# A change to a kernel

A Trainium2 kernel in raw Bass. Each change is traced through the code before it is run; then its result is given, and at the end why.

## The inputs

From the reference program:

~~~python
kernel_name = 'mk_adaln_d1_jaxref_r8_e18a4b'
~~~

The reference program's inputs, by name, type and shape:

~~~text
L0_attn_x: float32 [2, 1024, 256]
L0_attn_Wq: float32 [256, 256]
L0_attn_Wk: float32 [256, 256]
L0_attn_Wv: float32 [256, 256]
L0_attn_Wg1: float32 [256, 16]
L0_attn_Wg2: float32 [16, 256]
L0_attn_bg2: float32 [256]
L0_attn_Wgate: float32 [256, 256]
L0_attn_norm_w: float32 [16]
L0_attn_Wo: float32 [256, 256]
L0_ffn_gate_w: float32 [8, 256]
L0_ffn_expert_fc1: float32 [8, 176, 256]
L0_ffn_expert_fc2: float32 [8, 176, 256]
L0_ffn_expert_proj: float32 [8, 256, 176]
L0_ffn_shared_fc1: float32 [704, 256]
L0_ffn_shared_fc2: float32 [704, 256]
L0_ffn_shared_proj: float32 [256, 704]
L0_ffn_shared_gate_w: float32 [1, 256]
L0_c: float32 [2, 256]
L0_wmod: float32 [256, 1536]
~~~

## The kernel

This version passes the check below. Parts that the changes do not touch are left out, as marked.

~~~python
from contextlib import ExitStack
import concourse.bass as bass
from concourse import mybir
F32 = mybir.dt.float32
U32 = mybir.dt.uint32
I32 = mybir.dt.int32
ALU = mybir.AluOpType
ACT = mybir.ActivationFunctionType
AX_X = mybir.AxisListType.X
P = 128
BATCH, SEQ, HID = 2, 1024, 256
HEADS, HEAD = 16, 16
# ... lines 13 to 16 left out
NE, TOPK, FE, FS = 8, 2, 176, 704
TOK = BATCH * SEQ
KC = HID // P
NTILE = TOK // P
BLK = 512
NBLK = TOK // BLK
BPB = SEQ // BLK
TPB = BLK // P
CPB = BLK // CHUNK
NPAIR = P // 32
FTS = (FS + P - 1) // P
# ... lines 28 to 39 left out
NTH = NTILE // 2
# ... lines 41 to 44 left out
NROUT = NE + 1
SCALE = HEAD ** -0.5
FTAIL = FS - (FTS - 1) * P
SH_F = [(f * P, min(P, FS - f * P)) for f in range(FTS)]
# ... lines 49 to 54 stand in the diff
    def put(kind, blk, j):
        units.append(((kind, blk, j), BANKS[kind, j]))
    def turn(*keys):
        for key in keys:
            units.append((key, (units[-1][1] + 1) % ring[-1]))
    def part(kind, blk, i):
        turn(*([("SD", blk, 0), ("SD", blk, 1)] if kind == "D" else [("SA", blk, i)] + [("SB", blk, i)][:i < FTS - 1]))
    def fill(s, place):
        for kind, blk, i in FILL.get((s, place), ()):
            part(kind, blk, i)
    for kind, j in (("XT", 0), ("XT", 1), ("LR", 0), ("Z", 0), ("Z", 1)):
        put(kind, 0, j)
    for s in range(NBLK):
# ... lines 68 to 77 left out
        for kind, j in (("K", 1), ("Q", 0), ("Q", 1), ("V", 1), ("KT", 0), ("KT", 1)):
            put(kind, s, j)
            if (kind, j) == ("K", 1) and h >= 0:
# ... lines 81 to 98 left out
    ring.append(4)
# ... lines 100 to 102 left out
    fill(NBLK, "ln")
    turn(("HT", NBLK - 1, 0), ("HT", NBLK - 1, 1))
    fill(NBLK, "transposed")
    turn(("RT", NBLK - 1, 0), ("RX", NBLK - 1, 0))
# ... lines 107 to 118 stand in the diff
FILL = {}
for slot_, place_, n_ in FILL_PLACES:
    FILL[slot_, place_] = SHARED_PARTS[:n_]
    del SHARED_PARTS[:n_]
UNITS = unit_order()
TURN = {key: n for n, (key, _) in enumerate(UNITS)}
BANK_OF = dict(UNITS)
LAST_IN_BANK = {key: next((k for k, w in reversed(UNITS[:n]) if w == at), None) for n, (key, at) in enumerate(UNITS)}
def free_dims(ap, dims):
    return bass.AP(ap.tensor, ap.offset, [list(ap.ap[0])] + [list(d) for d in dims])
def adaln_moe(nc, x, cT, wmod, wq, wk, wv, wg1, wg2, bg2, wgate, norm_w, wo,
              router, e_up, e_down, s_up, s_down, out):
    with ExitStack() as ctx:
# ... lines 132 to 137 left out
        xs_dram = nc.dram_tensor("xs_sorted", (XS_ROWS, HX), F32, kind="Internal").ap()
        mod_dram = nc.dram_tensor("mod_rows", (BATCH, 4 * HID), F32, kind="Internal").ap()
        ys_dram = nc.dram_tensor("ys_tokens", (TOPK * TOK, HID), F32, kind="Internal").ap()
        work = [ps("work0", [P, 512]), ps("work1", [P, 512])]
        at_ps = [ps(f"at_ps{j}", [P, 512]) for j in range(NPAIR)]
        o_ps = [ps("o_even", [P, 512]), ps("o_odd", [P, 512])]
        x_sb = sb("x_sb", [P, NTILE, HID])
        xn = sb("xn", [P, TPB, HID])
        xn2 = sb("xn2", [P, TPB, HID])
        h2tok = sb("h2tok", [P, NTILE, HX])
# ... lines 148 to 158 left out
        hs = sb("hs", [P, FTS, BLK])
        arena = sb("arena", [P, 12288])
        taken = [0]
        def part(n):
            taken[0] += n
            assert taken[0] <= 12288
            return arena[:, taken[0] - n:taken[0]]
        qeo = part(KC * BLK * 2).rearrange("p (g c h l) -> p g c h l", g=KC, c=CPB, h=2)
        kh = part(KC * BLK).rearrange("p (g n) -> p g n", g=KC)
# ... lines 168 to 194 left out
        tmp = sb("tmp", [P, 2, HID])
# ... lines 196 to 222 left out
        sdn_sb = sb("sdn_sb", [P, FTS, HID])
# ... lines 224 to 278 left out
        unit_full, modr_full, nmr_ready, ld_modr = sem("unit_full"), sem("modr_full"), sem("nmr_ready"), sem("ld_modr")
        dve_step, act_step, pool_step = sem("dve_step"), sem("act_step"), sem("pool_step")
# ... lines 281 to 293 left out
        sq_ready, mln_done, rms_ready, m_ready, y_ready = (
            sem(n) for n in ("sq_ready", "mln_done", "rms_ready", "m_ready", "y_ready"))
# ... lines 296 to 298 left out
        silu_done, hs_ready, shev_done = sem("silu_done"), sem("hs_ready"), sem("shev_done")
        picked_ready, rank_full, rank_read, dlog_ready, pexp_ready, posu_ready, texp_ready = (
            sem(n) for n in ("picked_ready", "rank_full", "rank_read", "dlog_ready", "pexp_ready", "posu_ready",
# ... lines 302 to 312 left out
        comb_done, out_stored = sem("comb_done"), [sem(f"out_stored{i}") for i in range(TPB)]
        def released(key):
            kind, blk, j = key
            return {
# ... lines 317 to 326 left out
                "HT": [(h2T_ready, 2 * blk + j + 1)],
                "RT": [(rt_ready, blk + 1)],
                "RX": [(logit_ready, blk + 1)],
                "RK": [(rank_read, 2)],
                "SA": [(silu_done, FTS * blk + j + 1)] if j < FTS - 1 else [(hs_ready, FTS * blk + j + 1)],
                "SB": [(hs_ready, FTS * blk + j + 1)],
# ... lines 333 to 339 stand in the diff
            def __init__(self, eng, s):
                self.eng, self.s, self.n = eng, s, 0
            def did(self, ins):
# ... lines 343 to 345 left out
            def sync(self):
                self.eng.wait_ge(self.s, self.n)
        block = ctx.enter_context(nc.Block())
        @block.sync
        def _(sp):
            sp.dma_start(x_sb[:, 0:TPB, :], x[0:BLK, :].rearrange("(t p) c -> p t c", p=P)).then_inc(ld_x[0], 16)
# ... lines 352 to 366 left out
            for i in range(1, NBLK):
                sp.dma_start(x_sb[:, i * TPB:(i + 1) * TPB, :],
# ... lines 369 to 374 left out
            for k in range(KC):
                up_rows = s_up[k * P:(k + 1) * P, :].rearrange("p (a f) -> p a f", a=2)
                sp.dma_start(sup_sb[:, k, :, :], up_rows[:, :, 0:(FTS - 1) * P]).then_inc(ld_sh, 16)
                sp.dma_start(sup_tail[:, k, :].rearrange("p (a f) -> p a f", a=2),
                             up_rows[:, :, (FTS - 1) * P:FS]).then_inc(ld_sh, 16)
            sp.dma_start(sdn_sb[:, 0:FTS - 1, :],
                         s_down[0:(FTS - 1) * P, :].rearrange("(f p) n -> p f n", p=P)).then_inc(ld_sh, 16)
            for r in range(0, P, FTAIL):
                sp.dma_start(sdn_sb[r:r + FTAIL, FTS - 1, :], s_down[(FTS - 1) * P:FS, :]).then_inc(ld_sh, 16)
            sp.wait_ge(modf_ready, 1)
            for b in range(BATCH):
                for w, made in enumerate((mod_gain, mod_raw, mod_raw, mod_gain)):
# ... lines 387 to 411 left out
            sp.wait_ge(xs_ready, 16 * TOPK * NTILE)
# ... lines 413 to 425 left out
            for j, s in enumerate(ys_stored):
                sp.wait_ge(s, 16 * len(range(j, ETILES, 4)))
            for q in range(NBLK):
                for k in range(TOPK):
                    r0 = k * TOK + q * BLK
                    sp.dma_start(yin[:, q, k, :, :], ys_dram[r0:r0 + BLK, :].rearrange("(t p) c -> p t c", p=P)
                                 ).then_inc(ld_y[q], 16)
            for t in range(NTILE):
                sp.wait_ge(comb_done, t + 1)
                sp.dma_start(out[t * P:(t + 1) * P, :], x_sb[:, t, :]).then_inc(out_stored[t % TPB], 16)
            for s in out_stored:
                sp.wait_ge(s, 16 * (NTILE // TPB))
        @block.gpsimd
        def _(pool):
            g = nc.gpsimd
# ... lines 441 to 477 left out
            steps.did(g.iota(tok_i[:, :], [[P, NTILE]], base=-NOWHERE, channel_multiplier=1))
# ... lines 479 to 482 left out
            for b in range(BATCH):
                steps.did(g.memset(h2tok[:, b * (NTILE // BATCH):(b + 1) * (NTILE // BATCH), X_BATCH], float(b)))
# ... lines 485 to 580 left out
        def silu_up(act, a, blk, f):
            m = SH_F[f][1]
            if blk >= 1 and f == 0:
                wait_unit(act, ("SD", blk - 1, 1))
            wait_unit(act, ("SA", blk, f))
            if f < FTS - 1:
                a.activation(hs[0:m, f, :], bank(("SA", blk, f))[0:m, :], ACT.Silu).then_inc(silu_done, 1)
                return
            for jj in range(2):
                ins = a.activation(hs[jj * m:(jj + 1) * m, f, 0:BLK // 2],
                                   bank(("SA", blk, f))[0:m, jj * (BLK // 2):(jj + 1) * (BLK // 2)], ACT.Silu)
            ins.then_inc(silu_done, 1)
        @block.scalar
        def _(act):
# ... lines 595 to 606 left out
                steps.did(a.activation(lnv[:, which, :], mv[:, which, :, 1], ACT.Ln, bias=eps_c[:, 0:1]))
                steps.sync()
                a.activation(rstd[:, which, :], lnv[:, which, :], ACT.Exp, scale=-0.5).then_inc(ln_rstd[which], 1)
            rstd_of(0, 1, 0)
# ... lines 611 to 618 stand in the diff
                for k in range(KC):
                    wait_unit(act, ("HT", b, k))
                    a.activation(h2T_of[b][:, k, :], bank(("HT", b, k))[:, :], ACT.Copy).then_inc(h2T_ready, 1)
            def evac_router(b):
# ... lines 623 to 625 left out
                a.activation(rt_sb[:, :], bank(("RT", b, 0))[:, 0:P], ACT.Copy).then_inc(rt_ready, 1)
# ... lines 627 to 630 left out
            def evac_v(s, jj):
                wait_unit(act, ("V", s, jj))
                for t in range(2):
                    ins = a.activation(free_dims(vpad[:, 2 * jj + t, 0, 0:1], [[64, KC * NPAIR], [48, 2], [1, HEAD]]),
                                       bank(("V", s, jj))[:, t * HID:(t + 1) * HID]
                                       .rearrange("p (r h v) -> p r h v", h=2, v=HEAD), ACT.Copy)
                ins.then_inc(v_ready, 1)
            def evac_xT(s):
                row = s // BPB
                for k in range(KC):
                    wait_unit(act, ("XT", s, k))
                    a.activation(hT[:, k, :], bank(("XT", s, k))[:, :], ACT.Identity,
                                 bias=cols[:, 0, k, row:row + 1], scale=cols[:, 1, k, row:row + 1]).then_inc(ht_ready, 1)
            def x_rows(s):
                act.wait_ge(nmr_ready, s)
                for t in range(TPB):
                    ins = a.activation(xn[:, t, :], x_sb[:, s * TPB + t, :], ACT.Identity,
                                       bias=nmr[:, 0, t:t + 1], scale=rstd[:, 0, t:t + 1])
                ins.then_inc(xn_ready, 1)
            def evac_low_rank(s):
# ... lines 651 to 653 left out
                a.activation(tT[:, :], bank(("LR", s, 0))[:, :], ACT.Identity,
                             bias=lr_bias[:, 0:1]).then_inc(tt_ready, 1)
            def z_abs(s):
                for gr in range(KC):
                    wait_unit(act, ("Z", s, gr))
                    a.activation(za[:, gr, :], bank(("Z", s, gr))[:, :], ACT.Abs).then_inc(zabs_done, 1)
# ... lines 660 to 684 left out
            def out_rms(b):
                for e in range(2):
                    act.wait_ge(ms_full, 2 * b + e + 1)
                    a.activation(sq[:, e, :], at_ps[e][:, :], ACT.Ln, bias=eps_c[:, 0:1]).then_inc(mln_done, 1)
                for e in range(2):
                    act.wait_ge(mln_done, 2 * b + e + 1)
# ... lines 691 to 703 left out
            for s in range(NBLK + 1):
# ... lines 705 to 710 left out
                if s < NBLK:
                    if s >= 2:
                        act.wait_ge(m_ready, 2 * (s - 1))
                    for gr in range(KC):
                        wait_unit(act, ("G", s, gr))
                        a.activation(sg[:, s % 2, gr, :], bank(("G", s, gr))[:, :], ACT.Silu).then_inc(sg_ready, 1)
# ... lines 717 to 747 left out
                if FILL.get((s, "norm")):
                    silu_tables()
                    fill(s, "norm")
                if s < NBLK:
                    evac_v(s, 1)
                    for gr in range(KC):
                        wait_unit(act, ("KT", s, gr))
                        a.activation(ktok[:, :, gr, :], bank(("KT", s, gr))[:, :].rearrange("p (t c) -> p t c", t=TPB),
# ... lines 756 to 767 left out
            evac_router(NBLK - 1)
            exp_ln_tables()
            sgate_exp(NBLK - 1)
# ... lines 771 to 788 stand in the diff
            def copy_odd_rows(w, e):
                a.activation(tail_odd[CHUNK:CHUNK + FE1, w % 2, :], edn[0:FE1, 0, bass.ds(e, 1), :].rearrange("p a n -> p (a n)"),
                             ACT.Copy).then_inc(odd_ready, 1)
            def group(i0, q0, tiles=EGRP, first=False, last=False):
                act.load(ereg, texp_u[0:1, bass.ds(i0, EGRP)])
                e = [act.snap(r, min_val=0, max_val=NE - 1) for r in ereg]
                for u in range(tiles):
# ... lines 796 to 801 left out
                    if not (last and u + 2 >= tiles):
                        evac_rows(i0 + u + 2, u)
# ... lines 804 to 806 left out
            group(ESLOTS - EGRP, ESLOTS // 2 - XPAIRS, tiles=ETILES - ESLOTS + EGRP, last=True)
            for f in range(EARLY_UP, FTS):
                silu_up(act, a, NBLK - 1, f)
        def pick_experts(dve, v, steps, hf):
            tl = slice(hf * NTH, (hf + 1) * NTH)
# ... lines 812 to 823 left out
        def token_weights(dve, v, steps, hf):
            tl = slice(hf * NTH, (hf + 1) * NTH)
# ... lines 826 to 835 left out
        def copy_ranks(dve, v, hf, bank_):
            te = bank_[:, NTH * NE:2 * NTH * NE].rearrange("p (t e) -> p e t", t=NTH)
            v.tensor_copy(tot[hf], te).then_inc(rank_read, 1)
            v.tensor_copy(posf[hf], bank_[:, 0:NTH * NE].rearrange("p (t e) -> p t e", t=NTH)).then_inc(rank_read, 1)
        def positions(dve, v, steps, hf):
            dve.wait_ge(rank_read, 2 * hf + 2)
# ... lines 842 to 888 left out
        def _(dve):
# ... lines 890 to 899 left out
            def ln_rows(which, n, dst, tile0, last_sem):
# ... lines 901 to 904 left out
                for t in range(TPB):
                    ins = v.tensor_scalar(dst[:, t, :], x_sb[:, tile0 + t, :], rstd[:, which, t:t + 1],
# ... lines 907 to 918 left out
            modc = bank(("MODC", 0, 0))[:, 0:4 * BATCH].rearrange("p (w k b) -> p w k b", w=2, k=KC)
# ... lines 920 to 940 left out
            def mult_up(blk, f):
                m = SH_F[f][1]
                dve.wait_ge(silu_done, FTS * blk + f + 1)
                if f < FTS - 1:
                    wait_unit(dve, ("SB", blk, f))
                    v.tensor_tensor(hs[:, f, :], bank(("SB", blk, f))[:, :], hs[:, f, :], ALU.mult).then_inc(hs_ready, 1)
                    return
                for jj in range(2):
                    h = hs[jj * m:(jj + 1) * m, f, 0:BLK // 2]
                    ins = v.tensor_tensor(h, bank(("SA", blk, f))[m:2 * m, jj * (BLK // 2):(jj + 1) * (BLK // 2)], h, ALU.mult)
                ins.then_inc(hs_ready, 1)
            def scale_sdn():
                wait_unit(dve, ("SD", NBLK - 2, 1))
                steps.sync()
                v.tensor_tensor(sdn_sb[:, :, :], sdn_sb[:, :, :],
                                rows[:, BATCH - 1, GB, :].unsqueeze(1).broadcast_to([P, FTS, HID]),
                                ALU.mult).then_inc(sdn_scaled, 1)
            def add_scaled_down(jj):
                wait_unit(dve, ("SD", NBLK - 1, jj))
                for t in range(2):
                    tile = (NBLK - 1) * TPB + 2 * jj + t
                    ins = v.scalar_tensor_tensor(
                        out=x_sb[:, tile, :], in0=bank(("SD", NBLK - 1, jj))[:, t * HID:(t + 1) * HID],
                        scalar=sgate[:, tile:tile + 1], in1=x_sb[:, tile, :], op0=ALU.mult, op1=ALU.add)
                    ins.then_inc(comb_done, 1)
            def add_down(blk, jj):
                wait_unit(dve, ("SD", blk, jj))
                steps.sync()
                for t in range(2):
                    tile = blk * TPB + 2 * jj + t
                    ins = v.scalar_tensor_tensor(
                        out=tmp[:, t, :], in0=bank(("SD", blk, jj))[:, t * HID:(t + 1) * HID],
                        scalar=sgate[:, tile:tile + 1], in1=rows[:, blk // BPB, GB, :], op0=ALU.mult, op1=ALU.mult)
                    if t:
                        ins.then_inc(shev_done, 1)
                    else:
                        steps.did(ins)
                dve.wait_ge(shev_done, 2 * blk + jj + 1)
                steps.sync()
                xv = x_sb[:, blk * TPB + 2 * jj:blk * TPB + 2 * jj + 2, :]
                steps.did(v.tensor_tensor(xv, xv, tmp[:, :, :], ALU.add))
                if (blk, jj) == (NBLK - 2, 1):
                    scale_sdn()
            def fill(s, place, part=slice(None)):
                for kind, blk, i in FILL.get((s, place), ())[part]:
                    if kind == "U":
                        mult_up(blk, i)
                    else:
                        add_down(blk, 0)
                        add_down(blk, 1)
            def evac_logits(b):
                tl = slice(b * TPB, (b + 1) * TPB)
                wait_unit(dve, ("RX", b, 0))
                v.tensor_copy(logits[:, tl, :], bank(("RX", b, 0))[:, 0:P].rearrange("p (t e) -> p t e", t=TPB)[:, :, 0:NROUT]
# ... lines 995 to 1002 left out
            def sgate_of(b):
                tl = slice(b * TPB, (b + 1) * TPB)
# ... lines 1005 to 1009 left out
            def z_min(s):
# ... lines 1011 to 1013 left out
                for gr in range(KC):
                    wait_unit(dve, ("Z", s, gr))
                    dve.wait_ge(zabs_done, 2 * s + gr + 1)
                    v.tensor_scalar(gk[:, gr, :], bank(("Z", s, gr))[:, :], 0.0, None, ALU.min).then_inc(zmin_done, 1)
# ... lines 1018 to 1029 left out
            def mask_scores(n):
                if n >= 2:
                    dve.wait_ge(set_used, n - 1)
                for j in range(NPAIR):
                    dve.wait_ge(at_full, NPAIR * n + j + 1)
                    v.copy_predicated(atm[:, n % 2, j, :], causal[:, :, :].bitcast(U32).rearrange("p r l -> p (r l)"),
                                      at_ps[j][:, :]).then_inc(atm_ready, 1)
# ... lines 1037 to 1053 left out
            def add_out(b, jj):
# ... lines 1055 to 1060 left out
                xv = x_sb[:, b * TPB + 2 * jj:b * TPB + 2 * jj + 2, :]
# ... lines 1062 to 1089 left out
            for s in range(NBLK + 1):
# ... lines 1091 to 1121 left out
                if s < NBLK:
                    for gr in range(KC):
                        wait_unit(dve, ("K", s, gr))
                        dve.wait_ge(neg_ready, 2 * s + gr + 1)
                        v.tensor_tensor(kh[:, gr, :], bank(("K", s, gr))[:, :], er_neg[:, gr, :], ALU.mult).then_inc(kh_ready, 1)
# ... lines 1127 to 1178 left out
            def expert_h(i, u):
                dve.wait_ge(esilu_done, i + 1)
                v.tensor_tensor(hidden(u), at_ps[2 + u % 2][:, FE:2 * FE], hidden(u), ALU.mult).then_inc(h_ready, 1)
# ... lines 1182 to 1191 left out
            def evac_y(i0, q0, u):
                dve.wait_ge(down_full, q0 + u // 2 + 1)
                dve.wait_ge(gain_ready, i0 + u + 2 - u % 2)
                v.scalar_tensor_tensor(out=yout[:, (u // 2) % 2, u % 2, :], in0=work[u % 2][:, 0:HID],
                                       scalar=goal[:, (u // 2) % XPAIRS, u % 2, 1:2], in1=row_gain[:, u % 2, :],
                                       op0=ALU.mult, op1=ALU.mult).then_inc(y_out, 1)
            def y_slot_free(i0, u):
                n = 16 * (u // 4)
                if not isinstance(i0, int) or i0 or n:
                    dve.wait_ge(ys_stored[u % 4], i0 * 4 + n)
            def group(i0, q0, tiles=EGRP, first=False):
                for u in range(0, tiles, 2):
# ... lines 1204 to 1207 left out
                    if u + 1 < tiles:
                        expert_h(i0 + u + 1, u + 1)
                    for t in range(2):
# ... lines 1211 to 1213 left out
                        elif not first:
# ... lines 1215 to 1222 left out
            group(ESLOTS - EGRP, ESLOTS // 2 - XPAIRS, tiles=ETILES - ESLOTS + EGRP)
# ... lines 1224 to 1227 left out
            def combine(n):
# ... lines 1229 to 1233 left out
                steps.sync()
                xv = x_sb[:, t:t + 2, :]
                if t >= NTILE - TPB:
# ... lines 1237 to 1251 stand in the diff
            if f == FTS - 1:
                o = begin(("SA", blk, f))
                for k in range(KC):
                    ins = t_.matmul(o[:, :], sup_tail[:, k, :], h2T_of[blk][:, k, :],
# ... lines 1256 to 1262 stand in the diff
                                    start=(k == 0), stop=(k == KC - 1))
                ins.then_inc(unit_full, 1)
        def shared_down(pe, t_, begin, blk, between=lambda: None):
            pe.wait_ge(hs_ready, FTS * (blk + 1) - 1)
            if blk == NBLK - 1:
                pe.wait_ge(sdn_scaled, 1)
            o = []
            for jj in range(2):
                o.append(begin(("SD", blk, jj)))
                for t in range(2):
                    tk = slice((2 * jj + t) * P, (2 * jj + t + 1) * P)
# ... lines 1274 to 1289 stand in the diff
            def begin(key):
                if LAST_IN_BANK[key]:
                    for s, val in released(LAST_IN_BANK[key]):
                        pe.wait_ge(s, val)
                return bank(key)
            def project(key, w, gr, rhs, between=lambda: None):
                o = begin(key)
                for k in range(KC):
                    ins = t_.matmul(o[:, :], w[:, k, gr * P:(gr + 1) * P], rhs[:, k, :],
                                    start=(k == 0), stop=(k == KC - 1))
                    if k < KC - 1:
                        between()
                ins.then_inc(unit_full, 1)
            pe.wait_ge(csil_ready, 1)
            pe.wait_ge(ld_mod, 16)
            o = begin(("MODC", 0, 0))
            for w in range(2):
                for h in range(KC):
                    for k in range(KC):
                        c0 = w * HID + h * P
                        ins = t_.matmul(o[:, (w * KC + h) * BATCH:(w * KC + h + 1) * BATCH], wmod_sb[:, k, c0:c0 + P],
                                        csil[:, k, :], start=(k == 0), stop=(k == KC - 1))
            ins.then_inc(unit_full, 1)
            pe.wait_ge(csilb_ready, 1)
            def mod_rows():
                pe.wait_ge(ld_modr, 16)
                for k in range(KC):
                    for w in range(4):
                        ins = t_.matmul(o_ps[0][32 * w:32 * w + 32, 0:HID], csil_b[:, k, :, :].rearrange("p b n -> p (b n)"),
                                        wmod_sb[:, k, (w + 2) * HID:(w + 3) * HID], start=(k == 0), stop=(k == KC - 1),
                                        skip_group_check=True)
                ins.then_inc(modr_full, 1)
            pe.wait_ge(ident_ready, 1)
            def score(n, q, j):
                tl, gr = q // KC, q % KC
                r = slice(32 * j, 32 * j + 32)
                for e in range(2):
                    c = 4 * (n % 2) + 2 * tl + e
                    ins = t_.matmul(at_ps[j][CHUNK * e:CHUNK * (e + 1), q * P:(q + 1) * P],
# ... lines 1329 to 1348 left out
            def o_reg(gr, t):
                return slice((gr * TPB + t) * CHUNK, (gr * TPB + t + 1) * CHUNK)
            def from_state(b):
                opened = [False, False]
                for t in range(TPB):
                    for gr in range(KC):
                        for e in range(2):
                            c = 2 * t + e
                            if c > 0 or b % BPB > 0:
                                for j in range(NPAIR):
                                    r = slice(32 * j, 32 * j + 32)
                                    t_.matmul(o_ps[e][r, o_reg(gr, t)], tst[r, gr, c, :],
                                              qf[r, gr, c * CHUNK:(c + 1) * CHUNK],
                                              start=not opened[e], stop=False, skip_group_check=True)
                                opened[e] = True
            def from_chunk(b, n):
                pe.wait_ge(atm_ready, NPAIR * (n + 1))
                for tl in range(2):
                    t = 2 * (n % 2) + tl
                    for gr in range(KC):
                        for h in range(2):
                            q = (tl * KC + gr) * P + h * CHUNK
                            for e in range(2):
                                ks = slice(CHUNK * e, CHUNK * (e + 1))
                                for j in range(NPAIR):
                                    ins = t_.matmul(o_ps[e][32 * j:32 * j + 32, o_reg(gr, t)],
                                                    vpad[ks, t, gr * NPAIR + j, 32 * h:32 * h + 32],
# ... lines 1376 to 1383 stand in the diff
                        shared_down(pe, t_, begin, blk)
            def transpose_h2(b):
                pe.wait_ge(h2tok_ready, b + 1)
                for k in range(KC):
                    o = begin(("HT", b, k))
                    for t in range(TPB):
                        ins = t_.transpose(o[:, t * P:(t + 1) * P], h2tok[:, b * TPB + t, k * P:(k + 1) * P], ident[:, :])
                    ins.then_inc(unit_full, 1)
            def router(b):
                pe.wait_ge(h2T_ready, 2 * b + 2)
                o = begin(("RT", b, 0))
                for k in range(KC):
                    for t in range(TPB):
                        ins = t_.matmul(o[32 * t:32 * t + 32, 0:P], rout_sb[:, k, :], h2T_of[b][:, k, t * P:(t + 1) * P],
                                        start=(k == 0), stop=(k == KC - 1), skip_group_check=True)
                ins.then_inc(unit_full, 1)
            def logits_by_token(b):
                pe.wait_ge(rt_ready, b + 1)
                o = begin(("RX", b, 0))
                t_.transpose(o[:, 0:P], rt_sb[:, :], ident[:, :]).then_inc(unit_full, 1)
            def ranks(hf, o, done):
# ... lines 1405 to 1407 left out
                t_.matmul(o[:, 0:n], tri[:, :], pv, start=True, stop=True)
                t_.matmul(o[:, n:2 * n], ones[:, :], pv, start=True, stop=True).then_inc(done, 1)
            def values(s, jj):
                o = begin(("V", s, jj))
                for t in range(2):
                    tk = slice((2 * jj + t) * P, (2 * jj + t + 1) * P)
                    for k in range(KC):
                        ins = t_.matmul(o[:, t * HID:(t + 1) * HID], hT[:, k, tk], wv_sb[:, k, :],
                                        start=(k == 0), stop=(k == KC - 1))
                ins.then_inc(unit_full, 1)
            def transpose_x(s):
                pe.wait_ge(xn_ready, s + 1)
                for k in range(KC):
                    o = begin(("XT", s, k))
                    for t in range(TPB):
                        ins = t_.transpose(o[:, t * P:(t + 1) * P], xn[:, t, k * P:(k + 1) * P], ident[:, :])
                    ins.then_inc(unit_full, 1)
            def low_rank(s):
                pe.wait_ge(ht_ready, 2 * s + 2)
                o = begin(("LR", s, 0))
                for gr in range(KC):
                    for k in range(KC):
                        r = slice(32 * (2 * gr + k), 32 * (2 * gr + k) + 32)
                        ins = t_.matmul(o[r, :], wg1_sb[:, k, :], hT[:, k, :], start=True, stop=True)
                ins.then_inc(unit_full, 1)
            def gate_logits(s):
                pe.wait_ge(tt_ready, s + 1)
                o = [begin(("Z", s, gr)) for gr in range(KC)]
                for gr in range(KC):
                    r = slice(64 * gr, 64 * gr + 64)
                    t_.matmul(o[gr][:, :], wg2_sb[r, gr * P:(gr + 1) * P], tT[r, :], start=True, stop=True
                              ).then_inc(unit_full, 1)
            def mean_squares(b):
                for e in range(2):
                    pe.wait_ge(sq_ready, 2 * b + e + 1)
                    t_.matmul(at_ps[e][:, :], bd16[:, :], sq[:, e, :], start=True, stop=True).then_inc(ms_full, 1)
            def key_rows(s):
                for gr in range(KC):
# ... lines 1446 to 1449 left out
                    ins.then_inc(unit_full, 1)
            def project_out(b, jj):
# ... lines 1452 to 1460 left out
                ins.then_inc(unit_full, 1)
            def key_values(s, e):
                if e == 0:
                    pe.wait_ge(ktok_ready, 2 * s + 2)
                    pe.wait_ge(v_ready, 2 * s + 2)
                    if s >= 1:
                        pe.wait_ge(mln_done, 2 * s)
# ... lines 1468 to 1483 left out
            for s in range(NBLK + 1):
# ... lines 1485 to 1527 left out
                if h >= 0 and s == NBLK:
                    logits_by_token(h)
                    ranks(0, begin(("RK", 0, 0)), unit_full)
# ... lines 1531 to 1560 left out
            fill(NBLK, "ln")
            transpose_h2(NBLK - 1)
            fill(NBLK, "transposed")
            router(NBLK - 1)
# ... lines 1565 to 1571 stand in the diff
                at_least(pe, xT_ready, i, -1)
                for k in range(KC):
                    ins = t_.transpose(at_ps[u % 2][:, k * P:(k + 1) * P], xt[:, u // 2, u % 2, k * P:(k + 1) * P],
                                       ident[:, :])
                ins.then_inc(xt_full, 1)
            def i0_loads(i, u):
                return (i - u) * (32 // EGRP) + 32
            def at_least(eng, s, i, d):
                if not isinstance(i, int) or i + d > 0:
                    eng.wait_ge(s, i + d if d else i)
            def up(i, u, e):
                pe.wait_ge(xT_ready, i + 1)
                at_least(pe, h_ready, i, -1)
                for k in range(KC):
                    ins = t_.matmul(at_ps[2 + u % 2][:, 0:2 * FE], xT[:, u % 2, k * P:(k + 1) * P],
                                    eup[:, bass.ds(e, 1), k, :].rearrange("p a n -> p (a n)"), start=(k == 0), stop=(k == KC - 1))
                ins.then_inc(up_full, 1)
            def hid_T(i, q, w, tiles=2):
                pe.wait_ge(h_ready, i + tiles)
                at_least(pe, hTe_ready, q, -1)
                o, hid = o_ps[w % 2], esil[:, w % 2, :]
                for t in range(tiles):
                    f0 = t * (ODD0 + FE1)
                    t_.transpose(o[:, t * P:(t + 1) * P], hid[:, f0:f0 + P], ident[:, :])
                m = FE1 if tiles == 1 else CHUNK + FE1
# ... lines 1597 to 1602 stand in the diff
                    t_.matmul(work[t][:, 0:HID], hTe[:, w % 2, t * P:(t + 1) * P],
                              main[:, bass.ds(e[t], 1), :].rearrange("p a n -> p (a n)"), start=True, stop=False)
                ins = t_.matmul(work[0][:, 0:HID], hTe[0:FE1, w % 2, 2 * P:3 * P],
                                edn[0:FE1, 1, bass.ds(e[0], 1), :].rearrange("p a n -> p (a n)"), start=False, stop=True)
                if tiles == 2:
                    pe.wait_ge(odd_ready, q + 1)
                    r = slice(CHUNK, CHUNK + FE1)
                    ins = t_.matmul(work[1][:, 0:HID], hTe[r, w % 2, 2 * P:3 * P], tail_odd[r, w % 2, :],
# ... lines 1611 to 1613 left out
            def fetch_experts(i0):
                pe.load(ereg, texp_u[0:1, bass.ds(i0, EGRP)])
            eprev = [pe.alloc_register(f"expert_prev{u}") for u in range(2)]
            def group(i0, q0, before=None, tiles=EGRP, last=False):
                e = [pe.snap(r, min_val=0, max_val=NE - 1) for r in ereg]
                def pair_behind(step, u):
                    if u:
                        step(i0 + u - 2, q0 + u // 2 - 1, u // 2 - 1, e[u - 2:u])
                    elif before is not None:
                        step(i0 - 2, q0 - 1, XPAIRS - 1, before)
                for u in range(0, tiles, 2):
                    up(i0 + u, u, e[u])
                    if not (last and u + 2 >= tiles):
                        rows_T(i0 + u + 2, (u + 2) % EGRP)
                    pair_behind(lambda i, q, w, _: hid_T(i, q, w), u)
                    if u + 1 < tiles:
# ... lines 1630 to 1635 stand in the diff
                            pe.reg_mov(r, v_)
                        if not last:
                            fetch_experts(i0 + EGRP)
# ... lines 1639 to 1660 stand in the diff
    import numpy as np
    import concourse.bacc as bacc
    from concourse.bass_utils import run_bass_kernel_spmd
    v = {n: np.asarray(a) for n, a in inputs.items()}
# ... lines 1665 to 1679 left out
    for name, a in arrays.items():
        a = np.ascontiguousarray(a)
        data[f"in_{name}"] = a
        args[name] = nc.dram_tensor(f"in_{name}", a.shape, mybir.dt.from_np(a.dtype), kind="ExternalInput").ap()
    out = nc.dram_tensor("out_rows", (TOK, HID), F32, kind="ExternalOutput").ap()
# ... lines 1685 to 1687 left out
~~~

## The check

Each version is built for the chip and then run in the instruction-level simulator with its race detector on. The run must end, and the outputs must be finite and agree with the reference within bounds. A version can fail by a data race, a semaphore race, a deadlock, NaN or inf, wrong values, a read of memory that it has not written, or a refusal by the build. The simulator fills memory that was never written with NaN and refuses most reads of bytes that still belong to an earlier tile.

## Change 1, to the kernel above

~~~diff
--- before.py
+++ after.py
@@ -49,6 +49,7 @@
 BANKS = {("G", 0): 0, ("G", 1): 1, ("V", 0): 0, ("HT", 0): 1, ("HT", 1): 0, ("K", 0): 1, ("RT", 0): 0, ("RX", 0): 0, ("K", 1): 2,
          ("Q", 0): 3, ("Q", 1): 1, ("V", 1): 0, ("KT", 0): 2, ("KT", 1): 3, ("XT", 0): 1, ("XT", 1): 0, ("WO", 0): 2,
          ("LR", 0): 3, ("WO", 1): 1, ("Z", 0): 2, ("Z", 1): 3}
+TAIL_BANKS = {1: (3, 2), 2: (4, 5), 3: (0, 1), 4: (3, 2), 5: (4,)}
 def unit_order():
     units = [(("MODC", 0, 0), 0)]
     ring = [2]
@@ -107,12 +108,12 @@
     fill(NBLK, "top2")
     fill(NBLK, "scatter")
     for f in range(EARLY_UP, FTS):
-        part("U", NBLK - 1, f)
-    part("D", NBLK - 1, 0)
+        units += [((kind, NBLK - 1, f), TAIL_BANKS[f][n]) for n, kind in enumerate(("SA", "SB")[:1 + (f < FTS - 1)])]
+    units += [(("SD", NBLK - 1, n), n) for n in range(2)]
     return units
 SHARED_PARTS = [(kind, blk, i) for blk in range(NBLK - 1)
                 for kind, n in (("U", FTS), ("D", 1)) for i in range(n)]
-EARLY_UP = 0
+EARLY_UP = 1
 SHARED_PARTS += [("U", NBLK - 1, f) for f in range(EARLY_UP)]
 FILL_PLACES = [(4, "gates", 1), (4, "half", 1), (4, "second", 1), (4, "norm", 4), (4, "stats", 1), (4, "ln", 3),
                (4, "transposed", 2), (4, "top2", 1), (4, "scatter", len(SHARED_PARTS))]
@@ -333,7 +334,7 @@
                 "SD": [(shev_done, 2 * blk + j + 1)],
             }[kind]
         def bank(key):
-            return (work + at_ps[2:])[BANK_OF[key]]
+            return (work + at_ps[2:] + at_ps[:2])[BANK_OF[key]]
         def wait_unit(eng, key):
             eng.wait_ge(unit_full, TURN[key] + 1)
         class Steps:
@@ -611,8 +612,8 @@
             def evac_mod_rows():
                 act.wait_ge(modr_full, 1)
                 a.activation(mod_raw, o_ps[0][:, 0:HID], ACT.Copy).then_inc(modr_ready, 1)
-            def fill(s, place):
-                for kind, blk, f in FILL.get((s, place), ()):
+            def fill(s, place, part=slice(None)):
+                for kind, blk, f in FILL.get((s, place), ())[part]:
                     if kind == "U":
                         silu_up(act, a, blk, f)
             def evac_h2T(b):
@@ -771,18 +772,19 @@
             weight_exps(1)
             silu_tables()
             fill(NBLK, "top2")
-            fill(NBLK, "scatter")
+            fill(NBLK, "scatter", slice(0, -EARLY_UP))
             def evac_rows(i, u):
                 act.wait_ge(xt_full, i + 1)
                 a.activation(xT[:, u % 2, :], at_ps[u % 2][:, 0:KC * P], ACT.Copy).then_inc(xT_ready, 1)
             def expert_silu(i, u):
                 act.wait_ge(up_full, i + 1)
                 a.activation(hidden(u), at_ps[2 + u % 2][:, 0:FE], ACT.Silu).then_inc(esilu_done, 1)
+            evac_rows(0, 0)
+            evac_rows(1, 1)
+            fill(NBLK, "scatter", slice(-EARLY_UP, None))
             act.wait_ge(texp_ready, 1)
             act.wait_ge(ld_ex, 16 * (NE + 3))
             ereg = [act.alloc_register(f"odd_expert{u}") for u in range(EGRP)]
-            evac_rows(0, 0)
-            evac_rows(1, 1)
             def odd_rows(q, w, e):
                 act.wait_ge(down_full, q - 1)
                 copy_odd_rows(w, e)
@@ -1237,15 +1239,15 @@
                     steps.did(v.tensor_tensor(xv, y0, xv, ALU.add))
                 else:
                     v.tensor_tensor(xv, y0, xv, ALU.add).then_inc(comb_done, 2)
-            for f in range(FTS):
+            for f in range(EARLY_UP, FTS):
                 mult_up(NBLK - 1, f)
-                for n in ((), (), (0,), (1, 2), (3, 4), (5, 6))[f]:
+                for n in {3: (0,), 4: (1, 2, 3), 5: (4, 5, 6)}.get(f, ()):
                     combine(n)
             combine(NTILE // 2 - 1)
             steps.sync()
             for jj in range(2):
                 add_scaled_down(jj)
-        def shared_up(pe, t_, begin, blk, f):
+        def shared_up(pe, t_, begin, blk, f, kinds=("SA", "SB")):
             if blk == 0 and f == 0:
                 pe.wait_ge(ld_sh, 16 * (2 * KC + 3))
             f0, m = SH_F[f]
@@ -1256,7 +1258,8 @@
                                     start=(k == 0), stop=(k == KC - 1))
                 ins.then_inc(unit_full, 1)
                 return
-            for kind, w in (("SA", 0), ("SB", 1)):
+            for kind in kinds:
+                w = ("SA", "SB").index(kind)
                 o = begin((kind, blk, f))
                 for k in range(KC):
                     ins = t_.matmul(o[0:m, :], sup_sb[:, k, w, f0:f0 + m], h2T_of[blk][:, k, :],
@@ -1274,16 +1277,21 @@
                     for f in range(FTS - 1):
                         t_.matmul(o[jj][:, t * HID:(t + 1) * HID], hs[:, f, tk], sdn_sb[:, f, :],
                                   start=(t == 0 and f == 0), stop=False, skip_group_check=True)
-                if jj == 0:
+                if blk == NBLK - 1:
+                    pe.wait_ge(hs_ready, FTS * NBLK)
+                    short_rows(t_, o, [(0, jj), (1, jj)])
+                elif jj == 0:
                     between()
-            pe.wait_ge(hs_ready, FTS * (blk + 1))
-            for t in range(2):
-                for jj in range(2):
-                    r = slice(jj * FTAIL, (jj + 1) * FTAIL)
-                    ins = t_.matmul(o[jj][:, t * HID:(t + 1) * HID], hs[r, FTS - 1, t * P:(t + 1) * P],
-                                    sdn_sb[r, FTS - 1, :], start=False, stop=True, skip_group_check=True)
-                    if t == 1:
-                        ins.then_inc(unit_full, 1)
+            if blk < NBLK - 1:
+                pe.wait_ge(hs_ready, FTS * (blk + 1))
+                short_rows(t_, o, [(0, 0), (0, 1), (1, 0), (1, 1)])
+        def short_rows(t_, o, order):
+            for t, jj in order:
+                r = slice(jj * FTAIL, (jj + 1) * FTAIL)
+                ins = t_.matmul(o[jj][:, t * HID:(t + 1) * HID], hs[r, FTS - 1, t * P:(t + 1) * P],
+                                sdn_sb[r, FTS - 1, :], start=False, stop=True, skip_group_check=True)
+                if t == 1:
+                    ins.then_inc(unit_full, 1)
         @block.tensor
         def _(pe):
             t_ = nc.tensor
@@ -1376,8 +1384,8 @@
                                                     atm[ks, n % 2, j, q:q + CHUNK],
                                                     start=False, stop=(h == 1), skip_group_check=True)
                 ins.then_inc(set_used, 1)
-            def fill(s, place):
-                for kind, blk, i in FILL.get((s, place), ()):
+            def fill(s, place, part=slice(None)):
+                for kind, blk, i in FILL.get((s, place), ())[part]:
                     if kind == "U":
                         shared_up(pe, t_, begin, blk, i)
                     else:
@@ -1565,7 +1573,7 @@
             logits_by_token(NBLK - 1)
             assert FILL[NBLK, "top2"] == [("D", 1, 0)]
             shared_down(pe, t_, begin, 1, between=lambda: ranks(1, at_ps[1], rank_full))
-            fill(NBLK, "scatter")
+            fill(NBLK, "scatter", slice(0, -EARLY_UP - 1))
             def rows_T(i, u):
                 if u % 2 == 0:
                     pe.wait_ge(ld_xt[u // 2], 32 * (i // EGRP + 1) if isinstance(i, int) else i0_loads(i, u))
@@ -1597,6 +1605,8 @@
                 t_.transpose(o[0:m, 2 * P:3 * P], hid[:, P:P + m], ident[:, :]).then_inc(hTp_full, 1)
             def down(i, q, w, e, tiles=2):
                 pe.wait_ge(hTe_ready, q + 1)
+                if isinstance(i, int) and i == 0:
+                    pe.wait_ge(hs_ready, FTS * (NBLK - 1) + EARLY_UP)
                 at_least(pe, y_out, i, 0)
                 for t in range(tiles):
                     main = edn_odd if t else edn[:, 0, :, :]
@@ -1630,6 +1640,8 @@
                         up(i0 + u + 1, u + 1, e[u + 1])
                         if not (last and u + 3 >= tiles):
                             rows_T(i0 + u + 3, (u + 3) % EGRP)
+                    if last and u + 2 >= tiles:
+                        shared_up(pe, t_, begin, NBLK - 1, EARLY_UP, kinds=("SA",))
                     pair_behind(down, u)
                     if u == 0:
                         for r, v_ in zip(eprev, e[-2:]):
@@ -1639,22 +1651,25 @@
             def previous():
                 return [pe.snap(r, min_val=0, max_val=NE - 1) for r in eprev]
             pe.wait_ge(texp_ready, 1)
+            fetch_experts(0)
+            fill(NBLK, "scatter", slice(-EARLY_UP - 1, -EARLY_UP))
+            pe.wait_ge(mln_done, 2 * NBLK)
+            pe.wait_ge(rank_read, 4)
+            rows_T(0, 0)
+            rows_T(1, 1)
+            fill(NBLK, "scatter", slice(-EARLY_UP, None))
             pe.wait_ge(ld_ex, 16 * (NE + 3))
             pe.wait_ge(shev_done, 2 * NBLK - 2)
-            pe.wait_ge(hs_ready, FTS * (NBLK - 1) + EARLY_UP)
-            pe.wait_ge(mln_done, 2 * NBLK)
-            pe.wait_ge(rank_read, 4)
-            fetch_experts(0)
-            rows_T(0, 0)
-            rows_T(1, 1)
             group(0, 0)
             with pe.Fori(1, ESLOTS // EGRP - 1) as grp:
                 group(grp * EGRP, grp * XPAIRS, before=previous())
             group(ESLOTS - EGRP, ESLOTS // 2 - XPAIRS, before=previous(), tiles=ETILES - ESLOTS + EGRP, last=True)
             hid_T(ETILES - 1, EPAIRS - 1, XPAIRS - 1, tiles=1)
+            shared_up(pe, t_, begin, NBLK - 1, EARLY_UP, kinds=("SB",))
             down(ETILES - 1, EPAIRS - 1, XPAIRS - 1, previous()[0:1], tiles=1)
+            shared_up(pe, t_, begin, NBLK - 1, EARLY_UP + 1)
             pe.wait_ge(y_out, ETILES)
-            for f in range(EARLY_UP, FTS):
+            for f in range(EARLY_UP + 2, FTS):
                 shared_up(pe, t_, begin, NBLK - 1, f)
             shared_down(pe, t_, begin, NBLK - 1)
 def kernel(**inputs):
~~~

### Trace

1. Hunks in order.
- `TAIL_BANKS` is added, giving fixed PSUM banks for the block-3 up units.
- The tail of `unit_order` uses it, with SD at banks 0 and 1. `EARLY_UP` goes from 0 to 1.
- `bank()` gains index 4 = `at_ps[0]` and 5 = `at_ps[1]`.
- The scalar `fill` gains `part`. Scatter is split there, and `evac_rows(0/1)` moves ahead of the `texp_ready` and `ld_ex` waits.
- The vector tail starts at f=1, with a new combine schedule.
- `shared_up` gains `kinds`. `shared_down` gets per-jj short rows for block 3.
- The PE `fill` is sliced. `down` gets an `hs_ready` wait for i=0. Part of f=1 goes into the last group, the rest around the last `down`, and waits before group 0 are reordered.

2. Constants: FTS = 6, FTAIL = 64, NBLK = 4. SHARED_PARTS has 3·7 = 21 parts, plus ("U",3,0), so 22. The places before scatter take 1+1+1+4+1+3+2+1 = 14. Index 13 is ("D",1,0), which satisfies the assert for "top2". Scatter gets U(2,0..5), D2, U(3,0), 8 parts. PE `slice(0,-2)` is U(2,0..5), `slice(-2,-1)` is D2, and `slice(-1,None)` is U(3,0). Scalar `slice(0,-1)` covers U2 and D2 (D is skipped there), then U(3,0). No part is lost or doubled.

3. Does `unit_full` order match TURN? The tail list is SA31, SB31, SA32, SB32, SA33, SB33, SA34, SB34, SA35, SD0, SD1. PE emits SA31 in the last group, SB31 after the last `hid_T`, f=2 after the last `down`, f=3..5, then SD. D2 precedes U(3,0), as in the list. In `shared_down` block 3, jj=0 runs `[(0,0),(1,0)]` and increments at t=1, then jj=1 does the same. One increment per unit, same order.

4. Group 0 used to be behind `hs_ready`; now only `down(0)` is. `up(0)` and `up(1)` write banks 2 and 3 with no `h_ready` wait (`at_least` with 0-1 emits none; for i=1, 1-1=0 emits none). Could SA30/SB30 sit there? Let b be the bank of the unit before the "ln" fill. Then come 6 units (U1,1..3), HT 2, U(1,4) and U(1,5) 3, RT/RX 2, SD1 2, U2 11, SD2 2, which is 28 ≡ 0 mod 4. So SA30 is at b+1, SB30 at b+2, SD20 at b+3, SD21 at b. The value b depends on lines 100-102, left out. If the last two WO units use `("WO", 1): 1` and the "stats" part (U(1,0), two units) follows, b = 3, so SA30 and SB30 are in banks 0 and 1 and SD2 in 2 and 3. The placement of the waits fits exactly that: `shev_done` 6 before `up`, `hs_ready` 19 before `down`. This is inferred from the bank table and the place order, not printed.

5. With b=3, up(0) and up(1) overwrite SD20 and SD21, released by `pe.wait_ge(shev_done, 2 * NBLK - 2)`. `down(0)` writes work0/work1 after `hs_ready` ≥ 19, the multiply of (3,0). That multiply follows `silu_done` 19, so both readers are finished.

6. Early row transposes: `rows_T(0,0)` writes `at_ps[0]` and `rows_T(1,1)` writes `at_ps[1]`. Earlier users are the mean squares, closed by `mln_done` 8, and ranks(1), closed by `rank_read` 4. Both waits stand before the transposes. Scalar writes xT before its own `texp_ready`, but `xt_full` comes from PE after PE's `texp_ready`, so that order carries over. Those copies need no expert weights or registers.

7. Deadlock at the head: PE runs D2 after `texp_ready`, and U(3,0) after the rows, which need `xs_ready`. Scalar runs U(3,0) after `evac_rows(1)`, and its input waits SD21. PE issues D2, rows 0, rows 1, U(3,0), which is consistent. A cycle would need the vector stream to run `add_down(2)` before it produces the expert table, or `mult_up(3,0)` before the positions. Those lines (1127-1178) are left out. The vector `fill` already had a `part` argument and is unchanged. Nothing printed shows such a cycle; it remains a risk.

8. Last group: tiles is odd, as the `tiles=1` ending shows, so the final u is even and `up(ETILES-1)` is in bank 2. SA31 takes bank 3, last used by tile ETILES-2. The `up` wait gives only `h_ready` ≥ ETILES-2, which is too low. But `hid_T(ETILES-3)` comes just before it with `pe.wait_ge(h_ready, i + tiles)` = ETILES-1, so the vector read of bank 3 is over, and the scalar read before it.

9. SB31 takes bank 2 after `hid_T(ETILES-1, tiles=1)`, which waits `h_ready` ≥ ETILES. SA32 and SB32 take banks 4 and 5, where `LAST_IN_BANK` is None, so `begin` waits for nothing. The readers there are `evac_rows`, and `up(ETILES-1)` already waited `xT_ready` ≥ ETILES. SA33 and SB33 take banks 0 and 1 after `y_out` ≥ ETILES.

10. Reuse within the tail: SA34 on bank 3 waits `silu_done` 20 (SA31). SB34 on bank 2 waits `hs_ready` 20. SA35 on bank 4 waits `silu_done` 21. SD30 on bank 0 waits `silu_done` 22, SD31 on bank 1 `hs_ready` 22. Scalar and vector reach f=1 after their last groups, whose work PE finishes with no wait on f=1. PE's first such wait, in SA34, comes after the final `down`. No cycle.

11. `shared_down` block 3: `start` only at t=0, f=0 clears the bank's bits, and the t=1 columns then overwrite, the idiom the Trainium skill's PSUM page allows for disjoint columns. Short rows wait `hs_ready` 24 and accumulate on the same bank. While vector reads bank 0 for jj=0, PE writes bank 1. `sdn_scaled` is still awaited before the rhs is read. Other blocks keep the old order of short rows.

12. hs reuse: the block-3 f=0 silu waits SD(2,1), when all block-2 reads are done, and f≥1 follows in scalar order. Combine numbers: {3:0; 4:1,2,3; 5:4,5,6}, then 7, so each of 0..7 once and `comb_done` keeps its order. Tiles 12-15 are combined before `steps.sync()` and the scaled add.

13. Weighing: every printed reuse closes. The riskiest new access is `up(0)` and `up(1)` on banks 2 and 3 without the `hs_ready` wait, closed by the ring arithmetic with `pe.wait_ge(shev_done, 2 * NBLK - 2)` if b=3. Next is the unseen vector order around scatter. The forecast is a pass, with those two as remaining doubt.

Verdict before the run: it passes the check (chance of passing: 79 in 100).

### Result

The version passed the check. It also gave the right result on a Trainium2 chip.

## Why change 1 passed

A near version failed with a data race:

~~~text
PsumBankConflict: PSUM bank conflict (core 0): DVE READ(at_ps2) and the earlier PE WRITE(at_ps2) both use PSUM bank 4, partitions 0-31, and nothing orders them: the earlier instruction is PE instruction #1572 and engine DVE is only synchronized with PE instructions through #1567.
Prior Instruction I-4563 :  PE Matmult out=[dt.float32@at_ps2_set+256:[[512, 128], [1, 256]]] in=[dt.float32@sdn_sb_set+1024:[[1536, 128], [1, 256]], dt.float32@hs_set+2176:[[3072, 128], [1, 128]]] start_tensor_calc=False stop_tensor_calc=False tile_size=(128, 128) tile_position=(0, 0) 
[cut]
~~~

From that version to this one (the hunks that bear on the fault; 2 others are left out):

~~~diff
--- before.py
+++ after.py
@@ -332,5 +332,5 @@
                 "SA": [(silu_done, FTS * blk + j + 1)] if j < FTS - 1 else [(hs_ready, FTS * blk + j + 1)],
                 "SB": [(hs_ready, FTS * blk + j + 1)],
-                "SD": [(shev_done, 2 * blk + 2)],
+                "SD": [(shev_done, 2 * blk + j + 1)],
             }[kind]
         def bank(key):
@@ -959,7 +958,7 @@
                                 rows[:, BATCH - 1, GB, :].unsqueeze(1).broadcast_to([P, FTS, HID]),
                                 ALU.mult).then_inc(sdn_scaled, 1)
-            def add_scaled_down(t):
-                wait_unit(dve, ("SD", NBLK - 1, t))
-                for jj in range(2):
+            def add_scaled_down(jj):
+                wait_unit(dve, ("SD", NBLK - 1, jj))
+                for t in range(2):
                     tile = (NBLK - 1) * TPB + 2 * jj + t
                     ins = v.scalar_tensor_tensor(
@@ -967,21 +966,21 @@
                         scalar=sgate[:, tile:tile + 1], in1=x_sb[:, tile, :], op0=ALU.mult, op1=ALU.add)
                     ins.then_inc(comb_done, 1)
-            def add_down(blk, t):
-                wait_unit(dve, ("SD", blk, t))
-                steps.sync()
-                for jj in range(2):
+            def add_down(blk, jj):
+                wait_unit(dve, ("SD", blk, jj))
+                steps.sync()
+                for t in range(2):
                     tile = blk * TPB + 2 * jj + t
                     ins = v.scalar_tensor_tensor(
-                        out=tmp[:, jj, :], in0=bank(("SD", blk, jj))[:, t * HID:(t + 1) * HID],
+                        out=tmp[:, t, :], in0=bank(("SD", blk, jj))[:, t * HID:(t + 1) * HID],
                         scalar=sgate[:, tile:tile + 1], in1=rows[:, blk // BPB, GB, :], op0=ALU.mult, op1=ALU.mult)
-                    if jj:
+                    if t:
                         ins.then_inc(shev_done, 1)
                     else:
                         steps.did(ins)
-                dve.wait_ge(shev_done, 2 * blk + t + 1)
-                steps.sync()
-                xv = x_sb[:, blk * TPB:(blk + 1) * TPB, :].rearrange("p (j t) c -> p t j c", t=2)[:, t, :, :]
+                dve.wait_ge(shev_done, 2 * blk + jj + 1)
+                steps.sync()
+                xv = x_sb[:, blk * TPB + 2 * jj:blk * TPB + 2 * jj + 2, :]
                 steps.did(v.tensor_tensor(xv, xv, tmp[:, :, :], ALU.add))
-                if (blk, t) == (NBLK - 2, 1):
+                if (blk, jj) == (NBLK - 2, 1):
                     scale_sdn()
             def fill(s, place, part=slice(None)):
@@ -1271,20 +1270,27 @@
             if blk == NBLK - 1:
                 pe.wait_ge(sdn_scaled, 1)
-            o = [begin(("SD", blk, jj)) for jj in range(2)]
-            for t in range(2):
-                for jj in range(2):
+            o = []
+            for jj in range(2):
+                o.append(begin(("SD", blk, jj)))
+                for t in range(2):
                     tk = slice((2 * jj + t) * P, (2 * jj + t + 1) * P)
                     for f in range(FTS - 1):
                         t_.matmul(o[jj][:, t * HID:(t + 1) * HID], hs[:, f, tk], sdn_sb[:, f, :],
                                   start=(t == 0 and f == 0), stop=False, skip_group_check=True)
-                if t == 0:
-                    pe.wait_ge(hs_ready, FTS * (blk + 1))
-                for jj in range(2):
-                    r = slice(jj * FTAIL, (jj + 1) * FTAIL)
-                    ins = t_.matmul(o[jj][:, t * HID:(t + 1) * HID], hs[r, FTS - 1, t * P:(t + 1) * P],
-                                    sdn_sb[r, FTS - 1, :], start=False, stop=True, skip_group_check=True)
-                ins.then_inc(unit_full, 1)
-                if t == 0:
+                if blk == NBLK - 1:
+                    pe.wait_ge(hs_ready, FTS * NBLK)
+                    short_rows(t_, o, [(0, jj), (1, jj)])
+                elif jj == 0:
                     between()
+            if blk < NBLK - 1:
+                pe.wait_ge(hs_ready, FTS * (blk + 1))
+                short_rows(t_, o, [(0, 0), (0, 1), (1, 0), (1, 1)])
+        def short_rows(t_, o, order):
+            for t, jj in order:
+                r = slice(jj * FTAIL, (jj + 1) * FTAIL)
+                ins = t_.matmul(o[jj][:, t * HID:(t + 1) * HID], hs[r, FTS - 1, t * P:(t + 1) * P],
+                                sdn_sb[r, FTS - 1, :], start=False, stop=True, skip_group_check=True)
+                if t == 1:
+                    ins.then_inc(unit_full, 1)
         @block.tensor
         def _(pe):
~~~

PSUM accesses by two engines conflict by bank and 32-partition quadrant, not by column; the message and the PSUM page agree. The place most easily broken is `shared_down`, where each SD bank holds two column halves.

In the near version each unit was one `t` across both banks. After the first `unit_full`, PE went on to `t` = 1 in the same banks, while `add_down(blk, t)` or `add_scaled_down(t)` read `t` = 0. The message fits. The PE write at `at_ps2_set+256` is the second half. `hs_set+2176` is 4·512 + 128 and `sdn_sb_set+1024` is 4·256, so jj = 0, t = 1, f = 4. The DVE read is likely the t = 0 read of `add_down`; the block is not named.

Here a unit is one bank. In blocks 0 to 2 `short_rows(t_, o, [(0, 0), (0, 1), (1, 0), (1, 1)])` increments for jj = 0 only at (1, 0), the last write of that unit's bank; only (1, 1), on the other bank, remains. In block 3 `short_rows(t_, o, [(0, jj), (1, jj)])` finishes the bank before its increment, and jj = 1 writes the other one. DVE waits on `("SD", blk, jj)` and reads only that bank. Release is per bank too: `2 * blk + j + 1`.

The trace in hindsight. The forecast was right. Step 11 decided it: "While vector reads bank 0 for jj=0, PE writes bank 1", with step 3 for one increment per unit. For blocks 0 to 2 step 11 only says the old order is kept; the last write before the increment was not traced there. Step 4 took b = 3 from left-out lines. The near message's SD write with jj = 0 in `at_ps2`, ring index 2, does not name the block and comes from another version. Step 7's doubt about the unseen vector order is settled by the pass, as far as a deadlock goes.

To carry over. When PE fills a PSUM bank in parts and another engine reads it, check that the semaphore increment the reader waits on follows the last matmul into the 32-partition quadrants of that bank that it reads, not only into the columns read, or that PE waits for the read before it writes there again.
